# A change to a kernel

A Trainium2 kernel in Tile for eight cores. Each change is traced through the code before it is run; then its result is given, and at the end why.

## The inputs

From the reference program:

~~~python
kernel_name = 'mk_cond_resid_d4_seqx_r2_62f061'
~~~

The reference program's inputs, by name, type and shape, before any split over the cores:

~~~text
x: bfloat16 [2, 2048, 512]
cond_1024: bfloat16 [2, 512]
L0_cond_Wx: bfloat16 [512, 512]
L0_cond_Wh: bfloat16 [512, 512]
L0_cond_b: bfloat16 [512]
L2_cond_W_ih: bfloat16 [512, 512]
L2_cond_W_hh: bfloat16 [512, 512]
L2_cond_b_ih: bfloat16 [512]
L2_cond_b_hh: bfloat16 [512]
L3_cond_Wz: bfloat16 [1024, 512]
L3_cond_bz: bfloat16 [512]
L3_cond_Wr: bfloat16 [1024, 512]
L3_cond_br: bfloat16 [512]
L3_cond_Wh: bfloat16 [1024, 512]
L3_cond_bh: bfloat16 [512]
L3_cond_Wp: bfloat16 [512, 512]
L3_cond_bp: bfloat16 [512]
~~~

## The kernel

This version passes the check below.

~~~python
import concourse.bass as bass
from concourse import mybir
from concourse.masks import make_identity
AF = mybir.ActivationFunctionType
OP = mybir.AluOpType
BF = mybir.dt.bfloat16
F32 = mybir.dt.float32
S = 8
NCH = 32
NB = NCH + 2
NA = NCH + 4
W0 = 15
W3 = 9
def input_shard_spec():
    return {}
def kernel(tc, ins, outs):
    nc = tc.nc
    out = outs[0]
    x = ins["x"]
    with (
        tc.sbuf_pool(name="w", bufs=1) as wp,
        tc.sbuf_pool(name="s", bufs=2) as sp,
        tc.psum_pool(name="ps", bufs=2) as pp,
    ):
        def urgent():
            return tc.high_priority(offset=100000)
        warm = wp.tile([128, 1], F32, name="warm")
        nc.vector.memset(warm[:], 0.0)
        nc.scalar.activation(warm[:], warm[:], AF.Sigmoid)
        pid = nc.sync.partition_id()
        gpid = nc.gpsimd.partition_id()
        def load_w(name, kt, eng):
            t = wp.tile([128, kt, 512], BF, name="w_" + name)
            eng.dma_start(out=t[:], in_=ins[name].rearrange("(k p) n -> p k n", p=128))
            return t
        xin = []
        hin = wp.tile([48, 512], BF, name="hin")
        for b in range(2):
            for hf in range(2):
                t = wp.tile([128, 512], BF, name=f"xin{b}{hf}")
                nc.sync.dma_start(out=t[:], in_=x[b, bass.ds(pid * 256 + 128 * hf, 128), :])
                xin.append((b, hf, t))
        for b in range(2):
            nc.sync.dma_start(
                out=hin[24 * b:24 * b + 24, :],
                in_=x[b, bass.ds((pid * 256 + 2048 - 24) % 2048, 24), :],
            )
        wx = load_w("L0_cond_Wx", 4, nc.gpsimd)
        rows = wp.tile([36, 128], BF, name="rows")
        nc.scalar.dma_start(out=rows[0:8, :], in_=ins["cond_1024"].rearrange("b (k p) -> (b k) p", p=128))
        bias_names = ["L0_cond_b", "L2_cond_b_ih", "L2_cond_b_hh", "L3_cond_bz", "L3_cond_br", "L3_cond_bh", "L3_cond_bp"]
        for i, n in enumerate(bias_names):
            nc.scalar.dma_start(out=rows[8 + 4 * i:12 + 4 * i, :], in_=ins[n].rearrange("(k p) -> k p", p=128))
        wh = load_w("L0_cond_Wh", 4, nc.sync)
        wih = load_w("L2_cond_W_ih", 4, nc.sync)
        condb = wp.tile([128, 2, 512], BF, name="condb")
        nc.sync.dma_start(out=condb[:], in_=ins["cond_1024"].rearrange("(o b) d -> o b d", o=1).broadcast_to([128, 2, 512]))
        whh = load_w("L2_cond_W_hh", 4, nc.sync)
        wz = load_w("L3_cond_Wz", 8, nc.sync)
        wc = load_w("L3_cond_Wh", 8, nc.sync)
        wr = load_w("L3_cond_Wr", 8, nc.sync)
        wpp = load_w("L3_cond_Wp", 4, nc.sync)
        ident = wp.tile([128, 128], BF, name="ident")
        make_identity(nc, ident[:])
        tab = wp.tile([128, 8], F32, name="tab")
        nc.gpsimd.memset(tab[:], 1.0)
        nc.gpsimd.memset(tab[:, 0:1], 0.0)
        nm = wp.tile([128, 1], F32, name="nm")
        nc.gpsimd.tensor_copy(nm[:], tab[:, bass.ds(gpid, 1)])
        X = wp.tile([128, S, 4, 2, NA], BF, name="X")
        nc.gpsimd.memset(X[:, :, :, :, NA - 1], 0.0)
        pst = pp.tile([128, 4, 48], BF, name="pst", tag="c", bufs=1)
        for k in range(4):
            nc.tensor.transpose(pst[:, k, :], hin[:, 128 * k:128 * k + 128], ident[0:48, 0:48])
        for b in range(2):
            nc.vector.tensor_copy(
                X[:, :, :, b, 0:3].rearrange("p s k c -> p k c s"),
                pst[:, :, 24 * b:24 * b + 24].rearrange("p k (c s) -> p k c s", s=S),
            )
        for i, (b, hf, t) in enumerate(xin):
            pst = pp.tile([128, 4, 128], BF, name="pst2", tag="b")
            for k in range(4):
                nc.tensor.transpose(pst[:, k, :], t[:, 128 * k:128 * k + 128], ident[:])
            dst = X[:, :, :, b, 3 + 16 * hf:19 + 16 * hf].rearrange("p s k c -> p k c s")
            src = pst[:].rearrange("p k (c s) -> p k c s", s=S)
            if i % 2 == 0:
                nc.vector.tensor_copy(dst, src)
            else:
                nc.scalar.copy(dst, src)
        cps = pp.tile([128, 40], BF, name="cps", tag="c", bufs=1)
        nc.tensor.transpose(cps[:, 0:36], rows[0:36, :], ident[0:36, 0:36])
        colsf = wp.tile([128, 36], F32, name="colsf")
        nc.vector.tensor_copy(colsf[:], cps[:, 0:36])
        condkb = colsf[:, 0:8].rearrange("p (b k) -> p k b", k=4)
        b0, bih, bhh, bz, br, bh, bp = [colsf[:, 8 + 4 * i:12 + 4 * i] for i in range(7)]
        h0m = wp.tile([128, 4, 2], F32, name="h0m")
        pm = wp.tile([128, 1], F32, name="pm")
        nc.vector.tensor_scalar(pm[:], nm[:], -1.0, 1.0, OP.mult, OP.add)
        nc.vector.tensor_scalar(h0m[:], condkb, pm[:], None, OP.mult)
        condbc = wp.tile([128, 4, 2, 128], BF, name="condbc")
        nc.gpsimd.tensor_copy(condbc[:], condkb.unsqueeze(3).broadcast_to([128, 4, 2, 128]))
        bpb = wp.tile([128, 4, 64], BF, name="bpb")
        nc.gpsimd.tensor_copy(bpb[:], bp.unsqueeze(2).broadcast_to([128, 4, 64]))
        wihT = wp.tile([128, 4, 512], BF, name="wihT")
        hterm = wp.tile([128, 4, 2], F32, name="hterm")
        junk = wp.tile([128, 512], F32, name="junk")
        bsum = wp.tile([128, 4], F32, name="bsum")
        def prep_l2():
            for k in range(4):
                ps = pp.tile([128, 4, 128], BF, name="wps", tag="c", bufs=1)
                for m in range(4):
                    nc.tensor.transpose(ps[:, m, :], wih[:, m, 128 * k:128 * k + 128], ident[:])
                nc.vector.tensor_copy(wihT[:, k, :], ps[:].rearrange("p m q -> p (m q)"))
            for m in range(4):
                for b in range(2):
                    nc.vector.scalar_tensor_tensor(junk[:], whh[:, m, :], 1.0, condb[:, b, :], OP.mult, OP.mult, accum_out=hterm[:, m, b:b + 1])
            nc.vector.tensor_tensor(bsum[:], bih, bhh, OP.add)
            nc.vector.tensor_tensor(hterm[:], hterm[:], bsum[:].unsqueeze(2).broadcast_to([128, 4, 2]), OP.add)
        H0 = wp.tile([128, S, 4, 2, NB], BF, name="H0")
        X3 = wp.tile([128, S, 4, 2, NB], BF, name="X3")
        XP = wp.tile([128, S, 3, 4, 2, NB], BF, name="XP")
        biases = [br, bz, bh]
        gw = [wr, wz, wc]
        def mid(o):
            j = W0 + o
            x1 = sp.tile([128, 4, 2, NB], BF, name="x1")
            nc.gpsimd.tensor_tensor(x1[:], X[:, j % S, :, :, j // S:j // S + NB], H0[:, o], OP.add)
            lg = pp.tile([128, 2, NB], F32, name="lg", tag="c", bufs=1)
            for b in range(2):
                for k in range(4):
                    nc.tensor.matmul(lg[:, b], condbc[:, k, b, :], x1[:, k, b, :], start=(k == 0), stop=(k == 3))
            l0 = sp.tile([128, NB], F32, name="l0")
            nc.vector.tensor_copy(l0[:], lg[:, 0])
            mx = sp.tile([128, NB], F32, name="mx")
            nc.vector.tensor_tensor(mx[:], l0[:], lg[:, 1], OP.max)
            a = sp.tile([128, 2, NB], F32, name="a")
            nc.vector.tensor_tensor(a[:], lg[:], mx[:].unsqueeze(1).broadcast_to([128, 2, NB]), OP.subtract)
            d = sp.tile([128, NB], F32, name="d")
            nc.vector.tensor_tensor(d[:], a[:, 0], a[:, 1], OP.subtract)
            wt = sp.tile([128, 2, NB], F32, name="wt")
            nc.scalar.activation(wt[:, 0], d[:], AF.Sigmoid, scale=512.0 ** -0.5)
            nc.scalar.activation(wt[:, 1], d[:], AF.Sigmoid, scale=-(512.0 ** -0.5))
            x2 = sp.tile([128, 4, 2, NB], BF, name="x2")
            nc.vector.scalar_tensor_tensor(
                x2[:].rearrange("p k b c -> p k (b c)"),
                wt[:].rearrange("p b c -> p (b c)").unsqueeze(1).broadcast_to([128, 4, 2 * NB]), 1.0,
                x1[:].rearrange("p k b c -> p k (b c)"), OP.add, OP.mult)
            ps = pp.tile([128, 4, 2, NB], F32, name="l2ps", tag="b")
            for m in range(4):
                for k in range(4):
                    nc.tensor.matmul(ps[:, m], wihT[:, k, 128 * m:128 * m + 128], x2[:, k], start=(k == 0), stop=(k == 3))
            t2 = sp.tile([128, 4, 2, NB], F32, name="t2")
            nc.vector.tensor_tensor(t2[:], ps[:], hterm[:].unsqueeze(3).broadcast_to([128, 4, 2, NB]), OP.add)
            t3 = sp.tile([128, 4, 2, NB], BF, name="t3")
            nc.scalar.activation(t3[:], t2[:], AF.Tanh)
            nc.gpsimd.tensor_tensor(X3[:, o], x2[:], t3[:], OP.add)
        def gates(o):
            for g in (1, 2, 0):
                ps = pp.tile([128, 4, 2, NB], F32, name="xpps", tag="b")
                for m in range(4):
                    for k in range(4):
                        nc.tensor.matmul(ps[:, m], gw[g][:, k, 128 * m:128 * m + 128], X3[:, o, k], start=(k == 0), stop=(k == 3))
                if g == 0:
                    for m in range(4):
                        nc.scalar.activation(XP[:, o, g, m], ps[:, m], AF.Identity, bias=biases[g][:, m:m + 1])
                else:
                    nc.vector.tensor_tensor(
                        XP[:, o, g].rearrange("p k b c -> p k (b c)"), ps[:].rearrange("p k b c -> p k (b c)"),
                        biases[g].unsqueeze(2).broadcast_to([128, 4, 2 * NB]), OP.add)
        XW = wp.tile([128, S, 4, 2, NA], BF, name="XW")
        def xw_slot(s):
            ps = pp.tile([128, 4, 2, NA], F32, name="xwps", tag="b")
            for m in range(4):
                for k in range(4):
                    nc.tensor.matmul(ps[:, m], wx[:, k, 128 * m:128 * m + 128], X[:, s, k], start=(k == 0), stop=(k == 3))
            nc.vector.tensor_tensor(
                XW[:, s].rearrange("p k b c -> p k (b c)"), ps[:].rearrange("p k b c -> p k (b c)"),
                b0.unsqueeze(2).broadcast_to([128, 4, 2 * NA]), OP.add)
        ws0 = wp.tile([128, 4, 2, NB], BF, name="ws0")
        def override(st, col):
            v = st[:, :, :, col]
            nc.vector.scalar_tensor_tensor(v, v, nm[:], h0m[:], OP.mult, OP.add)
        def start(rhs, n):
            hv = []
            for hf in range(2):
                ps = pp.tile([128, 2, 2, n], F32, name=f"r{hf}")
                hv.append(ps)
                nc.tensor.matmul(ps[:], ident[:], rhs[:, 2 * hf:2 * hf + 2], start=True, stop=False)
            return hv
        def mms(hv, w, k0, src, order):
            left = [2, 2]
            n = {0: 0, 1: 0}
            for kk, m in order:
                n[m // 2] += 1
                for k in (2 * kk, 2 * kk + 1):
                    nc.tensor.matmul(hv[m // 2][:, m % 2], w[:, k0 + k, 128 * m:128 * m + 128], src[:, k],
                                     start=False, stop=(n[m // 2] == 4 and k % 2 == 1))
        FAST = [(0, 0), (0, 1), (1, 0), (1, 1), (0, 2), (0, 3), (1, 2), (1, 3)]
        MIX = [(0, 0), (0, 1), (0, 2), (1, 0), (1, 1), (0, 3), (1, 2), (1, 3)]
        WIDE = [(0, 0), (0, 1), (0, 2), (0, 3), (1, 0), (1, 1), (1, 2), (1, 3)]
        prev = None
        for j in range(W0 + S):
            s, c = j % S, j // S
            if j < S:
                xw_slot(s)
            if j == 2:
                prep_l2()
            with urgent():
                if j == W0 - 1:
                    cur = ws0[:]
                elif j >= W0:
                    cur = H0[:, j - W0]
                else:
                    stt = sp.tile([128, 4, 2, NB], BF, name="st0")
                    cur = stt[:]
                if prev is None:
                    nc.scalar.activation(cur, XW[:, s, :, :, c:c + NB], AF.Tanh)
                else:
                    hv = start(XW[:, s, :, :, c:c + NB], NB)
                    mms(hv, wh, 0, prev, MIX)
                    for hf in range(2):
                        nc.scalar.activation(cur[:, 2 * hf:2 * hf + 2], hv[hf][:], AF.Tanh)
                if j == 7:
                    override(cur, 2)
                if j == 15:
                    override(cur, 1)
            prev = cur
            if j >= W0:
                mid(j - W0)
                gates(j - W0)
        def prop(h, dst):
            hv = start(bpb[:].rearrange("p k (b c) -> p k b c", b=2), NCH)
            mms(hv, wpp, 0, h, FAST)
            for hf in range(2):
                nc.scalar.activation(dst[:, 2 * hf:2 * hf + 2], hv[hf][:], AF.Tanh)
        ws3 = wp.tile([128, 4, 2, NCH], BF, name="ws3")
        e3 = wp.tile([128, 4, 2, NCH], BF, name="e3")
        every = [wp.tile([128, 8, 512], BF, name=f"every{q}") for q in range(4)]
        mine = [wp.tile([128, 512], BF, name=f"mine{q}") for q in range(4)]
        h = None
        ycat = None
        with tc.collective(replica_groups=[list(range(8))], shared_outs=[e[:] for e in every], sems=4) as cc:
            for j in range(W3 + S):
                o, c = j % S, j // S
                s = (S - W3 + j) % S
                xp = XP[:, o, :, :, :, c:c + NCH]
                with urgent():
                    hn = sp.tile([128, 4, 2, NCH], BF, name="h")
                    if h is None:
                        z = sp.tile([128, 4, 2, NCH], BF, name="z")
                        cd = sp.tile([128, 4, 2, NCH], BF, name="cd")
                        nc.scalar.activation(z[:], xp[:, 1], AF.Sigmoid)
                        nc.scalar.activation(cd[:], xp[:, 2], AF.Tanh)
                        nc.vector.tensor_tensor(hn[:], z[:], cd[:], OP.mult)
                    else:
                        rv = start(xp[:, 0], NCH)
                        mms(rv, wr, 4, h, FAST)
                        zp = pp.tile([128, 4, 2, NCH], F32, name="zp", bufs=1)
                        nc.tensor.matmul(zp[:], ident[:], xp[:, 1], start=True, stop=False)
                        for m in range(4):
                            for k in range(4):
                                nc.tensor.matmul(zp[:, m], wz[:, 4 + k, 128 * m:128 * m + 128], h[:, k], start=False, stop=(k == 3 and m == 3))
                        cv = start(xp[:, 2], NCH)
                        r = sp.tile([128, 4, 2, NCH], BF, name="r")
                        rh = sp.tile([128, 4, 2, NCH], BF, name="rh")
                        for hf in range(2):
                            q = slice(2 * hf, 2 * hf + 2)
                            nc.scalar.activation(r[:, q], rv[hf][:], AF.Sigmoid)
                            nc.vector.tensor_tensor(rh[:, q], r[:, q], h[:, q], OP.mult)
                        z = sp.tile([128, 4, 2, NCH], BF, name="z")
                        nc.scalar.activation(z[:], zp[:], AF.Sigmoid)
                        zh = sp.tile([128, 4, 2, NCH], BF, name="zh")
                        u = sp.tile([128, 4, 2, NCH], BF, name="u")
                        nc.vector.tensor_tensor(zh[:], z[:], h[:], OP.mult)
                        nc.vector.tensor_tensor(u[:], h[:], zh[:], OP.subtract)
                        mms(cv, wc, 4, rh[:], WIDE)
                        cd = sp.tile([128, 4, 2, NCH], BF, name="cd")
                        zc = sp.tile([128, 4, 2, NCH], BF, name="zc")
                        for hf in range(2):
                            q = slice(2 * hf, 2 * hf + 2)
                            nc.scalar.activation(cd[:, q], cv[hf][:], AF.Tanh)
                            nc.vector.tensor_tensor(zc[:, q], z[:, q], cd[:, q], OP.mult)
                            nc.vector.tensor_tensor(hn[:, q], u[:, q], zc[:, q], OP.add)
                    hl = hn[:]
                    h = hl
                    if s % 4 == 3:
                        if j == W3 + S - 1:
                            dst = e3[:]
                        elif j == W3 - 1:
                            dst = ws3[:]
                        else:
                            t = sp.tile([128, 4, 2, NCH], BF, name="hp")
                            dst = t[:]
                        prop(h, dst)
                        h = dst
                        if j == 0:
                            override(h, 1)
                        if j == 8:
                            override(h, 0)
                if j >= W3:
                    if s % 2 == 0:
                        ycat = sp.tile([128, 4, 2, 2, NCH], BF, name="ycat")
                    nc.gpsimd.tensor_tensor(ycat[:, :, s % 2], X3[:, o, :, :, c:c + NCH], hl, OP.add)
                    if s % 2 == 1:
                        q = s // 2
                        yp = pp.tile([128, 512], BF, name="yp", tag="c", bufs=1)
                        for k in range(4):
                            nc.tensor.transpose(yp[:, 128 * k:128 * k + 128], ycat[:, k].rearrange("p s b c -> p (s b c)"), ident[:])
                        nc.vector.tensor_copy(mine[q][:], yp[:])
                        cc.remote_dma_broadcast_einops(every[q][:], mine[q][:], remote_sem=cc.sems[q], repeat="R p f -> S p R f")
                        cc.wait_inc(cc.sems[q], 16, acquire=[every[q][:]])
        outv = out.rearrange("b (r c s) d -> b s c r d", c=NCH, s=S)
        for q in range(4):
            for s2 in range(2):
                for b in range(2):
                    p0 = 64 * s2 + 32 * b
                    nc.sync.dma_start(out=outv[b, 2 * q + s2], in_=every[q][p0:p0 + 32, :, :])
~~~

## The check

Each version is built for the chip and then run in the instruction-level simulator with its race detector on. The run must end, and the outputs must be finite and agree with the reference within bounds. A version can fail by a data race, a semaphore race, a deadlock, NaN or inf, wrong values, a read of memory that it has not written, or a refusal by the build. The simulator fills memory that was never written with NaN and refuses most reads of bytes that still belong to an earlier tile. Tile gives a tile its slot at its first write; tiles of one tag take their slots in the order in which the code first writes them, while other ready work may be reordered; a deadlock over slots is found when the kernel is built.

## Change 1, to the kernel above

~~~diff
--- before.py
+++ after.py
@@ -24,15 +24,16 @@
     ):
         def urgent():
             return tc.high_priority(offset=100000)
+        def load_w(name, kt, eng):
+            t = wp.tile([128, kt, 512], BF, name="w_" + name)
+            eng.dma_start(out=t[:], in_=ins[name].rearrange("(k p) n -> p k n", p=128))
+            return t
+        wx = load_w("L0_cond_Wx", 4, nc.scalar)
         warm = wp.tile([128, 1], F32, name="warm")
         nc.vector.memset(warm[:], 0.0)
         nc.scalar.activation(warm[:], warm[:], AF.Sigmoid)
         pid = nc.sync.partition_id()
         gpid = nc.gpsimd.partition_id()
-        def load_w(name, kt, eng):
-            t = wp.tile([128, kt, 512], BF, name="w_" + name)
-            eng.dma_start(out=t[:], in_=ins[name].rearrange("(k p) n -> p k n", p=128))
-            return t
         xin = []
         hin = wp.tile([48, 512], BF, name="hin")
         for b in range(2):
@@ -45,17 +46,18 @@
                 out=hin[24 * b:24 * b + 24, :],
                 in_=x[b, bass.ds((pid * 256 + 2048 - 24) % 2048, 24), :],
             )
-        wx = load_w("L0_cond_Wx", 4, nc.gpsimd)
-        rows = wp.tile([36, 128], BF, name="rows")
-        nc.scalar.dma_start(out=rows[0:8, :], in_=ins["cond_1024"].rearrange("b (k p) -> (b k) p", p=128))
-        bias_names = ["L0_cond_b", "L2_cond_b_ih", "L2_cond_b_hh", "L3_cond_bz", "L3_cond_br", "L3_cond_bh", "L3_cond_bp"]
-        for i, n in enumerate(bias_names):
-            nc.scalar.dma_start(out=rows[8 + 4 * i:12 + 4 * i, :], in_=ins[n].rearrange("(k p) -> k p", p=128))
+        rowsa = wp.tile([12, 128], BF, name="rowsa")
+        nc.sync.dma_start(out=rowsa[8:12, :], in_=ins["L0_cond_b"].rearrange("(k p) -> k p", p=128))
         wh = load_w("L0_cond_Wh", 4, nc.sync)
+        nc.sync.dma_start(out=rowsa[0:8, :], in_=ins["cond_1024"].rearrange("b (k p) -> (b k) p", p=128))
         wih = load_w("L2_cond_W_ih", 4, nc.sync)
         condb = wp.tile([128, 2, 512], BF, name="condb")
         nc.sync.dma_start(out=condb[:], in_=ins["cond_1024"].rearrange("(o b) d -> o b d", o=1).broadcast_to([128, 2, 512]))
         whh = load_w("L2_cond_W_hh", 4, nc.sync)
+        rowsb = wp.tile([24, 128], BF, name="rowsb")
+        bias_names = ["L2_cond_b_ih", "L2_cond_b_hh", "L3_cond_bz", "L3_cond_br", "L3_cond_bh", "L3_cond_bp"]
+        for i, n in enumerate(bias_names):
+            nc.sync.dma_start(out=rowsb[4 * i:4 * i + 4, :], in_=ins[n].rearrange("(k p) -> k p", p=128))
         wz = load_w("L3_cond_Wz", 8, nc.sync)
         wc = load_w("L3_cond_Wh", 8, nc.sync)
         wr = load_w("L3_cond_Wr", 8, nc.sync)
@@ -69,7 +71,7 @@
         nc.gpsimd.tensor_copy(nm[:], tab[:, bass.ds(gpid, 1)])
         X = wp.tile([128, S, 4, 2, NA], BF, name="X")
         nc.gpsimd.memset(X[:, :, :, :, NA - 1], 0.0)
-        pst = pp.tile([128, 4, 48], BF, name="pst", tag="c", bufs=1)
+        pst = pp.tile([128, 4, 48], BF, name="pst", tag="b")
         for k in range(4):
             nc.tensor.transpose(pst[:, k, :], hin[:, 128 * k:128 * k + 128], ident[0:48, 0:48])
         for b in range(2):
@@ -87,75 +89,113 @@
                 nc.vector.tensor_copy(dst, src)
             else:
                 nc.scalar.copy(dst, src)
-        cps = pp.tile([128, 40], BF, name="cps", tag="c", bufs=1)
-        nc.tensor.transpose(cps[:, 0:36], rows[0:36, :], ident[0:36, 0:36])
         colsf = wp.tile([128, 36], F32, name="colsf")
-        nc.vector.tensor_copy(colsf[:], cps[:, 0:36])
+        cps = pp.tile([128, 12], BF, name="cps", tag="b")
+        nc.tensor.transpose(cps[:], rowsa[:], ident[0:12, 0:12])
+        nc.vector.tensor_copy(colsf[:, 0:12], cps[:])
         condkb = colsf[:, 0:8].rearrange("p (b k) -> p k b", k=4)
         b0, bih, bhh, bz, br, bh, bp = [colsf[:, 8 + 4 * i:12 + 4 * i] for i in range(7)]
         h0m = wp.tile([128, 4, 2], F32, name="h0m")
         pm = wp.tile([128, 1], F32, name="pm")
-        nc.vector.tensor_scalar(pm[:], nm[:], -1.0, 1.0, OP.mult, OP.add)
-        nc.vector.tensor_scalar(h0m[:], condkb, pm[:], None, OP.mult)
+        nc.gpsimd.tensor_scalar(pm[:], nm[:], -1.0, 1.0, OP.mult, OP.add)
+        nc.gpsimd.tensor_scalar(h0m[:], condkb, pm[:], None, OP.mult)
         condbc = wp.tile([128, 4, 2, 128], BF, name="condbc")
         nc.gpsimd.tensor_copy(condbc[:], condkb.unsqueeze(3).broadcast_to([128, 4, 2, 128]))
-        bpb = wp.tile([128, 4, 64], BF, name="bpb")
-        nc.gpsimd.tensor_copy(bpb[:], bp.unsqueeze(2).broadcast_to([128, 4, 64]))
+        bpb = wp.tile([128, 4, 2, NCH], BF, name="bpb")
+        H0 = wp.tile([128, S, 4, 2, NB], BF, name="H0")
+        X3 = wp.tile([128, S, 4, 2, NB], BF, name="X3")
+        XP = wp.tile([128, S, 3, 4, 2, NB], BF, name="XP")
+        XW = wp.tile([128, S, 4, 2, NA], BF, name="XW")
         wihT = wp.tile([128, 4, 512], BF, name="wihT")
         hterm = wp.tile([128, 4, 2], F32, name="hterm")
         junk = wp.tile([128, 512], F32, name="junk")
         bsum = wp.tile([128, 4], F32, name="bsum")
-        def prep_l2():
-            for k in range(4):
-                ps = pp.tile([128, 4, 128], BF, name="wps", tag="c", bufs=1)
+        ws0 = wp.tile([128, 4, 2, NB], BF, name="ws0")
+        ws3 = wp.tile([128, 4, 2, NCH], BF, name="ws3")
+        e3 = wp.tile([128, 4, 2, NCH], BF, name="e3")
+        every = [wp.tile([128, 8, 512], BF, name=f"every{q}") for q in range(4)]
+        mine = [wp.tile([128, 512], BF, name=f"mine{q}") for q in range(4)]
+        biases = [br, bz, bh]
+        gw = [wr, wz, wc]
+        def xw_piece(s):
+            def go():
+                ps = pp.tile([128, 4, 2, NA], F32, name="xwps", tag="b")
+                for m in range(4):
+                    for k in range(4):
+                        nc.tensor.matmul(ps[:, m], wx[:, k, 128 * m:128 * m + 128], X[:, s, k], start=(k == 0), stop=(k == 3))
+                nc.vector.tensor_tensor(
+                    XW[:, s].rearrange("p k b c -> p k (b c)"), ps[:].rearrange("p k b c -> p k (b c)"),
+                    b0.unsqueeze(2).broadcast_to([128, 4, 2 * NA]), OP.add)
+            return [go]
+        def wih_piece(k):
+            def go():
+                ps = pp.tile([128, 4, 128], BF, name="wps", tag="b")
                 for m in range(4):
                     nc.tensor.transpose(ps[:, m, :], wih[:, m, 128 * k:128 * k + 128], ident[:])
                 nc.vector.tensor_copy(wihT[:, k, :], ps[:].rearrange("p m q -> p (m q)"))
-            for m in range(4):
+            return [go]
+        def hterm_piece(m):
+            def go():
                 for b in range(2):
                     nc.vector.scalar_tensor_tensor(junk[:], whh[:, m, :], 1.0, condb[:, b, :], OP.mult, OP.mult, accum_out=hterm[:, m, b:b + 1])
-            nc.vector.tensor_tensor(bsum[:], bih, bhh, OP.add)
-            nc.vector.tensor_tensor(hterm[:], hterm[:], bsum[:].unsqueeze(2).broadcast_to([128, 4, 2]), OP.add)
-        H0 = wp.tile([128, S, 4, 2, NB], BF, name="H0")
-        X3 = wp.tile([128, S, 4, 2, NB], BF, name="X3")
-        XP = wp.tile([128, S, 3, 4, 2, NB], BF, name="XP")
-        biases = [br, bz, bh]
-        gw = [wr, wz, wc]
-        def mid(o):
+            return [go]
+        def cols_piece():
+            def go():
+                cps = pp.tile([128, 24], BF, name="cpsb", tag="b")
+                nc.tensor.transpose(cps[:], rowsb[:], ident[0:24, 0:24])
+                nc.vector.tensor_copy(colsf[:, 12:36], cps[:])
+                nc.gpsimd.tensor_copy(bpb[:].rearrange("p k b c -> p k (b c)"), bp.unsqueeze(2).broadcast_to([128, 4, 2 * NCH]))
+                nc.vector.tensor_tensor(bsum[:], bih, bhh, OP.add)
+                nc.vector.tensor_tensor(hterm[:], hterm[:], bsum[:].unsqueeze(2).broadcast_to([128, 4, 2]), OP.add)
+            return [go]
+        x1s, x2s, wts = {}, {}, {}
+        def logit_piece(o):
             j = W0 + o
-            x1 = sp.tile([128, 4, 2, NB], BF, name="x1")
-            nc.gpsimd.tensor_tensor(x1[:], X[:, j % S, :, :, j // S:j // S + NB], H0[:, o], OP.add)
-            lg = pp.tile([128, 2, NB], F32, name="lg", tag="c", bufs=1)
-            for b in range(2):
-                for k in range(4):
-                    nc.tensor.matmul(lg[:, b], condbc[:, k, b, :], x1[:, k, b, :], start=(k == 0), stop=(k == 3))
-            l0 = sp.tile([128, NB], F32, name="l0")
-            nc.vector.tensor_copy(l0[:], lg[:, 0])
-            mx = sp.tile([128, NB], F32, name="mx")
-            nc.vector.tensor_tensor(mx[:], l0[:], lg[:, 1], OP.max)
-            a = sp.tile([128, 2, NB], F32, name="a")
-            nc.vector.tensor_tensor(a[:], lg[:], mx[:].unsqueeze(1).broadcast_to([128, 2, NB]), OP.subtract)
-            d = sp.tile([128, NB], F32, name="d")
-            nc.vector.tensor_tensor(d[:], a[:, 0], a[:, 1], OP.subtract)
-            wt = sp.tile([128, 2, NB], F32, name="wt")
-            nc.scalar.activation(wt[:, 0], d[:], AF.Sigmoid, scale=512.0 ** -0.5)
-            nc.scalar.activation(wt[:, 1], d[:], AF.Sigmoid, scale=-(512.0 ** -0.5))
-            x2 = sp.tile([128, 4, 2, NB], BF, name="x2")
-            nc.vector.scalar_tensor_tensor(
-                x2[:].rearrange("p k b c -> p k (b c)"),
-                wt[:].rearrange("p b c -> p (b c)").unsqueeze(1).broadcast_to([128, 4, 2 * NB]), 1.0,
-                x1[:].rearrange("p k b c -> p k (b c)"), OP.add, OP.mult)
-            ps = pp.tile([128, 4, 2, NB], F32, name="l2ps", tag="b")
-            for m in range(4):
-                for k in range(4):
-                    nc.tensor.matmul(ps[:, m], wihT[:, k, 128 * m:128 * m + 128], x2[:, k], start=(k == 0), stop=(k == 3))
-            t2 = sp.tile([128, 4, 2, NB], F32, name="t2")
-            nc.vector.tensor_tensor(t2[:], ps[:], hterm[:].unsqueeze(3).broadcast_to([128, 4, 2, NB]), OP.add)
-            t3 = sp.tile([128, 4, 2, NB], BF, name="t3")
-            nc.scalar.activation(t3[:], t2[:], AF.Tanh)
-            nc.gpsimd.tensor_tensor(X3[:, o], x2[:], t3[:], OP.add)
-        def gates(o):
-            for g in (1, 2, 0):
+            def go():
+                x1 = x1s[o]
+                lg = pp.tile([128, 2, NB], F32, name="lg", tag="b")
+                for b in range(2):
+                    for k in range(4):
+                        nc.tensor.matmul(lg[:, b], condbc[:, k, b, :], x1[:, k, b, :], start=(k == 0), stop=(k == 3))
+                l0 = sp.tile([128, NB], F32, name="l0")
+                nc.vector.tensor_copy(l0[:], lg[:, 0])
+                mx = sp.tile([128, NB], F32, name="mx")
+                nc.vector.tensor_tensor(mx[:], l0[:], lg[:, 1], OP.max)
+                a = sp.tile([128, 2, NB], F32, name="a")
+                nc.vector.tensor_tensor(a[:], lg[:], mx[:].unsqueeze(1).broadcast_to([128, 2, NB]), OP.subtract)
+                d = sp.tile([128, NB], F32, name="d")
+                nc.vector.tensor_tensor(d[:], a[:, 0], a[:, 1], OP.subtract)
+                wts[o] = d
+            def go2():
+                d = wts[o]
+                wt = sp.tile([128, 2, NB], F32, name="wt")
+                nc.scalar.activation(wt[:, 0], d[:], AF.Sigmoid, scale=512.0 ** -0.5)
+                nc.scalar.activation(wt[:, 1], d[:], AF.Sigmoid, scale=-(512.0 ** -0.5))
+                x2 = sp.tile([128, 4, 2, NB], BF, name="x2", bufs=3)
+                x2s[o] = x2
+                nc.vector.scalar_tensor_tensor(
+                    x2[:].rearrange("p k b c -> p k (b c)"),
+                    wt[:].rearrange("p b c -> p (b c)").unsqueeze(1).broadcast_to([128, 4, 2 * NB]), 1.0,
+                    x1s[o][:].rearrange("p k b c -> p k (b c)"), OP.add, OP.mult)
+            return [go, go2]
+        t2s = {}
+        def l2_piece(o):
+            def go():
+                x2 = x2s[o]
+                ps = pp.tile([128, 4, 2, NB], F32, name="l2ps", tag="b")
+                for m in range(4):
+                    for k in range(4):
+                        nc.tensor.matmul(ps[:, m], wihT[:, k, 128 * m:128 * m + 128], x2[:, k], start=(k == 0), stop=(k == 3))
+                t2 = sp.tile([128, 4, 2, NB], F32, name="t2")
+                t2s[o] = t2
+                nc.vector.tensor_tensor(t2[:], ps[:], hterm[:].unsqueeze(3).broadcast_to([128, 4, 2, NB]), OP.add)
+            def go2():
+                t3 = sp.tile([128, 4, 2, NB], BF, name="t3")
+                nc.scalar.activation(t3[:], t2s[o][:], AF.Tanh)
+                nc.gpsimd.tensor_tensor(X3[:, o], x2s[o][:], t3[:], OP.add)
+            return [go, go2]
+        def gate_piece(o, g):
+            def go():
                 ps = pp.tile([128, 4, 2, NB], F32, name="xpps", tag="b")
                 for m in range(4):
                     for k in range(4):
@@ -167,16 +207,31 @@
                     nc.vector.tensor_tensor(
                         XP[:, o, g].rearrange("p k b c -> p k (b c)"), ps[:].rearrange("p k b c -> p k (b c)"),
                         biases[g].unsqueeze(2).broadcast_to([128, 4, 2 * NB]), OP.add)
-        XW = wp.tile([128, S, 4, 2, NA], BF, name="XW")
-        def xw_slot(s):
-            ps = pp.tile([128, 4, 2, NA], F32, name="xwps", tag="b")
-            for m in range(4):
-                for k in range(4):
-                    nc.tensor.matmul(ps[:, m], wx[:, k, 128 * m:128 * m + 128], X[:, s, k], start=(k == 0), stop=(k == 3))
-            nc.vector.tensor_tensor(
-                XW[:, s].rearrange("p k b c -> p k (b c)"), ps[:].rearrange("p k b c -> p k (b c)"),
-                b0.unsqueeze(2).broadcast_to([128, 4, 2 * NA]), OP.add)
-        ws0 = wp.tile([128, 4, 2, NB], BF, name="ws0")
+            return [go]
+        late = []
+        def run(*pieces):
+            now = list(late)
+            late.clear()
+            for st in now:
+                st[0]()
+                if st[1:]:
+                    late.append(st[1:])
+            for pc in pieces:
+                pc[0]()
+                if pc[1:]:
+                    late.append(pc[1:])
+        queue = []
+        for o in range(S + 2):
+            if o < S:
+                queue.append(("lg", o, logit_piece(o)))
+            if 0 <= o - 1 < S:
+                queue.append(("l2", o - 1, l2_piece(o - 1)))
+            if 0 <= o - 2 < S:
+                for g in (1, 2, 0):
+                    queue.append(("xp", o - 2, gate_piece(o - 2, g)))
+        def hook(n):
+            got = [queue.pop(0)[2] for _ in range(min(n, len(queue)))]
+            run(*got)
         def override(st, col):
             v = st[:, :, :, col]
             nc.vector.scalar_tensor_tensor(v, v, nm[:], h0m[:], OP.mult, OP.add)
@@ -187,8 +242,14 @@
                 hv.append(ps)
                 nc.tensor.matmul(ps[:], ident[:], rhs[:, 2 * hf:2 * hf + 2], start=True, stop=False)
             return hv
+        def startz(rhs):
+            hv = []
+            for hf in range(2):
+                ps = pp.tile([128, 2, 2, NCH], F32, name=f"z{hf}", bufs=1)
+                hv.append(ps)
+                nc.tensor.matmul(ps[:], ident[:], rhs[:, 2 * hf:2 * hf + 2], start=True, stop=False)
+            return hv
         def mms(hv, w, k0, src, order):
-            left = [2, 2]
             n = {0: 0, 1: 0}
             for kk, m in order:
                 n[m // 2] += 1
@@ -198,14 +259,16 @@
         FAST = [(0, 0), (0, 1), (1, 0), (1, 1), (0, 2), (0, 3), (1, 2), (1, 3)]
         MIX = [(0, 0), (0, 1), (0, 2), (1, 0), (1, 1), (0, 3), (1, 2), (1, 3)]
         WIDE = [(0, 0), (0, 1), (0, 2), (0, 3), (1, 0), (1, 1), (1, 2), (1, 3)]
-        prev = None
-        for j in range(W0 + S):
-            s, c = j % S, j // S
-            if j < S:
-                xw_slot(s)
-            if j == 2:
-                prep_l2()
-            with urgent():
+        ET = mybir.EngineType
+        with tc.manual_schedule(engines={ET.PE, ET.Activation, ET.DVE}):
+            run(xw_piece(0))
+            run(xw_piece(1))
+            prev = None
+            nxt = None
+            N0 = W0 + S
+            def in0(j):
+                return XW[:, j % S, :, :, j // S:j // S + NB]
+            for j in range(N0):
                 if j == W0 - 1:
                     cur = ws0[:]
                 elif j >= W0:
@@ -214,77 +277,101 @@
                     stt = sp.tile([128, 4, 2, NB], BF, name="st0")
                     cur = stt[:]
                 if prev is None:
-                    nc.scalar.activation(cur, XW[:, s, :, :, c:c + NB], AF.Tanh)
+                    nc.scalar.activation(cur, in0(0), AF.Tanh)
                 else:
-                    hv = start(XW[:, s, :, :, c:c + NB], NB)
-                    mms(hv, wh, 0, prev, MIX)
+                    mms(nxt, wh, 0, prev, MIX)
                     for hf in range(2):
-                        nc.scalar.activation(cur[:, 2 * hf:2 * hf + 2], hv[hf][:], AF.Tanh)
+                        nc.scalar.activation(cur[:, 2 * hf:2 * hf + 2], nxt[hf][:], AF.Tanh)
                 if j == 7:
                     override(cur, 2)
                 if j == 15:
                     override(cur, 1)
-            prev = cur
-            if j >= W0:
-                mid(j - W0)
-                gates(j - W0)
-        def prop(h, dst):
-            hv = start(bpb[:].rearrange("p k (b c) -> p k b c", b=2), NCH)
-            mms(hv, wpp, 0, h, FAST)
-            for hf in range(2):
-                nc.scalar.activation(dst[:, 2 * hf:2 * hf + 2], hv[hf][:], AF.Tanh)
-        ws3 = wp.tile([128, 4, 2, NCH], BF, name="ws3")
-        e3 = wp.tile([128, 4, 2, NCH], BF, name="e3")
-        every = [wp.tile([128, 8, 512], BF, name=f"every{q}") for q in range(4)]
-        mine = [wp.tile([128, 512], BF, name=f"mine{q}") for q in range(4)]
-        h = None
-        ycat = None
-        with tc.collective(replica_groups=[list(range(8))], shared_outs=[e[:] for e in every], sems=4) as cc:
-            for j in range(W3 + S):
-                o, c = j % S, j // S
-                s = (S - W3 + j) % S
-                xp = XP[:, o, :, :, :, c:c + NCH]
-                with urgent():
-                    hn = sp.tile([128, 4, 2, NCH], BF, name="h")
+                if j >= W0:
+                    o = j - W0
+                    x1 = sp.tile([128, 4, 2, NB], BF, name="x1", bufs=4)
+                    x1s[o] = x1
+                    nc.gpsimd.tensor_tensor(x1[:], X[:, j % S, :, :, j // S:j // S + NB], cur, OP.add)
+                if j + 2 < S:
+                    run(xw_piece(j + 2))
+                elif j in (6, 7, 8, 9):
+                    run(hterm_piece(j - 6))
+                elif j in (10, 11, 12, 13):
+                    run(wih_piece(j - 10))
+                elif j == 14:
+                    run(cols_piece())
+                if j + 1 < N0:
+                    nxt = start(in0(j + 1), NB)
+                prev = cur
+                if j >= W0 + 2:
+                    hook(1 if j < W0 + 4 else 2)
+            while queue and not (queue[0][0] == "xp" and queue[0][1] >= 1):
+                hook(1)
+            def prop(h, dst):
+                hv = start(bpb[:], NCH)
+                mms(hv, wpp, 0, h, FAST)
+                for hf in range(2):
+                    nc.scalar.activation(dst[:, 2 * hf:2 * hf + 2], hv[hf][:], AF.Tanh)
+            def gin(j, g):
+                return XP[:, j % S, g, :, :, j // S:j // S + NCH]
+            N3 = W3 + S
+            h = None
+            ycat = None
+            ypend = []
+            rv = zv = cv = None
+            with tc.collective(replica_groups=[list(range(8))], shared_outs=[e[:] for e in every], sems=4) as cc:
+                for j in range(N3):
+                    o, c = j % S, j // S
+                    s = (S - W3 + j) % S
+                    hn = sp.tile([128, 4, 2, NCH], BF, name="h", bufs=3)
+                    halves = [slice(0, 2), slice(2, 4)]
                     if h is None:
                         z = sp.tile([128, 4, 2, NCH], BF, name="z")
                         cd = sp.tile([128, 4, 2, NCH], BF, name="cd")
-                        nc.scalar.activation(z[:], xp[:, 1], AF.Sigmoid)
-                        nc.scalar.activation(cd[:], xp[:, 2], AF.Tanh)
-                        nc.vector.tensor_tensor(hn[:], z[:], cd[:], OP.mult)
+                        nc.scalar.activation(z[:], gin(0, 1), AF.Sigmoid)
+                        nc.scalar.activation(cd[:], gin(0, 2), AF.Tanh)
+                        for q in halves:
+                            nc.vector.tensor_tensor(hn[:, q], z[:, q], cd[:, q], OP.mult)
                     else:
-                        rv = start(xp[:, 0], NCH)
                         mms(rv, wr, 4, h, FAST)
-                        zp = pp.tile([128, 4, 2, NCH], F32, name="zp", bufs=1)
-                        nc.tensor.matmul(zp[:], ident[:], xp[:, 1], start=True, stop=False)
-                        for m in range(4):
-                            for k in range(4):
-                                nc.tensor.matmul(zp[:, m], wz[:, 4 + k, 128 * m:128 * m + 128], h[:, k], start=False, stop=(k == 3 and m == 3))
-                        cv = start(xp[:, 2], NCH)
                         r = sp.tile([128, 4, 2, NCH], BF, name="r")
                         rh = sp.tile([128, 4, 2, NCH], BF, name="rh")
-                        for hf in range(2):
-                            q = slice(2 * hf, 2 * hf + 2)
+                        for hf, q in enumerate(halves):
                             nc.scalar.activation(r[:, q], rv[hf][:], AF.Sigmoid)
                             nc.vector.tensor_tensor(rh[:, q], r[:, q], h[:, q], OP.mult)
+                        mms(zv, wz, 4, h, FAST)
                         z = sp.tile([128, 4, 2, NCH], BF, name="z")
-                        nc.scalar.activation(z[:], zp[:], AF.Sigmoid)
-                        zh = sp.tile([128, 4, 2, NCH], BF, name="zh")
+                        w = sp.tile([128, 4, 2, NCH], BF, name="w")
                         u = sp.tile([128, 4, 2, NCH], BF, name="u")
-                        nc.vector.tensor_tensor(zh[:], z[:], h[:], OP.mult)
-                        nc.vector.tensor_tensor(u[:], h[:], zh[:], OP.subtract)
+                        for hf, q in enumerate(halves):
+                            nc.scalar.activation(z[:, q], zv[hf][:], AF.Sigmoid)
+                            nc.scalar.activation(w[:, q], zv[hf][:], AF.Sigmoid, scale=-1.0)
+                            nc.vector.tensor_tensor(u[:, q], w[:, q], h[:, q], OP.mult)
+                        hook(1)
                         mms(cv, wc, 4, rh[:], WIDE)
                         cd = sp.tile([128, 4, 2, NCH], BF, name="cd")
                         zc = sp.tile([128, 4, 2, NCH], BF, name="zc")
-                        for hf in range(2):
-                            q = slice(2 * hf, 2 * hf + 2)
+                        for hf, q in enumerate(halves):
                             nc.scalar.activation(cd[:, q], cv[hf][:], AF.Tanh)
                             nc.vector.tensor_tensor(zc[:, q], z[:, q], cd[:, q], OP.mult)
+                        for q in halves:
                             nc.vector.tensor_tensor(hn[:, q], u[:, q], zc[:, q], OP.add)
                     hl = hn[:]
+                    if j >= W3:
+                        if s % 2 == 0:
+                            ycat = sp.tile([128, 4, 2, 2, NCH], BF, name="ycat")
+                        nc.gpsimd.tensor_tensor(ycat[:, :, s % 2], X3[:, o, :, :, c:c + NCH], hl, OP.add)
+                        if s % 2 == 1:
+                            def send(q=s // 2, ycat=ycat):
+                                yp = pp.tile([128, 512], BF, name="yp", tag="b")
+                                for k in range(4):
+                                    nc.tensor.transpose(yp[:, 128 * k:128 * k + 128], ycat[:, k].rearrange("p s b c -> p (s b c)"), ident[:])
+                                nc.vector.tensor_copy(mine[q][:], yp[:])
+                                cc.remote_dma_broadcast_einops(every[q][:], mine[q][:], remote_sem=cc.sems[q], repeat="R p f -> S p R f")
+                                cc.wait_inc(cc.sems[q], 16, acquire=[every[q][:]])
+                            ypend.append(send)
                     h = hl
                     if s % 4 == 3:
-                        if j == W3 + S - 1:
+                        if j == N3 - 1:
                             dst = e3[:]
                         elif j == W3 - 1:
                             dst = ws3[:]
@@ -297,18 +384,21 @@
                             override(h, 1)
                         if j == 8:
                             override(h, 0)
-                if j >= W3:
-                    if s % 2 == 0:
-                        ycat = sp.tile([128, 4, 2, 2, NCH], BF, name="ycat")
-                    nc.gpsimd.tensor_tensor(ycat[:, :, s % 2], X3[:, o, :, :, c:c + NCH], hl, OP.add)
-                    if s % 2 == 1:
-                        q = s // 2
-                        yp = pp.tile([128, 512], BF, name="yp", tag="c", bufs=1)
-                        for k in range(4):
-                            nc.tensor.transpose(yp[:, 128 * k:128 * k + 128], ycat[:, k].rearrange("p s b c -> p (s b c)"), ident[:])
-                        nc.vector.tensor_copy(mine[q][:], yp[:])
-                        cc.remote_dma_broadcast_einops(every[q][:], mine[q][:], remote_sem=cc.sems[q], repeat="R p f -> S p R f")
-                        cc.wait_inc(cc.sems[q], 16, acquire=[every[q][:]])
+                    if j + 1 < N3:
+                        while queue and any(t == "xp" and i <= j + 1 for t, i, _ in queue):
+                            hook(1)
+                        rv = start(gin(j + 1, 0), NCH)
+                        hook(3)
+                        while queue and queue[0][0] == "xp" and queue[0][1] <= j + 2:
+                            hook(1)
+                        if ypend and s % 2 == 0:
+                            ypend.pop(0)()
+                        zv = startz(gin(j + 1, 1))
+                        cv = start(gin(j + 1, 2), NCH)
+                    else:
+                        while ypend:
+                            ypend.pop(0)()
+                hook(len(queue))
         outv = out.rearrange("b (r c s) d -> b s c r d", c=NCH, s=S)
         for q in range(4):
             for s2 in range(2):
~~~

### Trace

1. Hunks in order.
- `load_w` moves up, and `wx` is now loaded from `nc.scalar` before `warm`.
- `rows` splits into `rowsa` [12,128] and `rowsb` [24,128], both loaded from sync.
- `pst` and `cps` move to PSUM tag `b`, and `colsf` is filled in two parts.
- `pm` and `h0m` move to gpsimd, and `bpb` becomes [128,4,2,32].
- `prep_l2`, `mid`, `gates` and `xw_slot` become pieces run by `run`, `late`, `queue` and `hook`. `x1` gets bufs=4 and `x2` bufs=3.
- `startz` uses tags `z0`, `z1` (bufs=1) in place of `zp`.
- Both recurrences sit inside `tc.manual_schedule(engines={PE, Activation, DVE})`, with starts issued one step ahead. `w` = sigmoid(-z logits) replaces `zh`, and `send` is delayed.

2. PSUM banks. Tag `b` holds 2, `r0` and `r1` hold 2 each, `z0` and `z1` 1 each: 8 in all. No `tag="c"` remains, because `pst`, `cps`, `wps`, `lg` and `yp` all say `tag="b"`. The largest `b` tile is `xwps`, 4·2·36·4 = 1152 bytes, inside one 2 KiB bank. The eight banks of the Trainium skill's PSUM page are exactly filled. SBUF growth is a few small tiles.

3. Columns. `rowsa[8:12]` holds L0_cond_b and `rowsa[0:8]` the conditions, so transposing into `colsf[:, 0:12]` gives `condkb` at 0:8 and `b0` at 8:12. `rowsb` takes six biases, b_ih, b_hh, bz, br, bh, bp, at rows 0 to 23. They land in `colsf[:, 12:36]`, matching the views `8 + 4 * i` for i = 1 to 6. Counts 12 and 24 are even, so the paired bf16 transpose writes are whole words. Are `bz`, `bp` or `hterm` read before `cols_piece` at j=14? The first `l2` piece runs at j=19, the first gate at j=20, and `prop` comes later. `hterm_piece(0..3)` at j=6 to 9 precedes the bias add. Nothing is read unwritten here.

4. Gpsimd operands. `nc.gpsimd.tensor_scalar(h0m[:], condkb, pm[:], None, OP.mult)` reads SBUF only: `colsf`, `pm`. The `bpb` copy also reads `colsf`, never `cps`. The engine's PSUM ban is not touched, and every core works within its own partitions. Shapes [128,4,2] agree.

5. Layer 0 loop. Before it, XW[0] and XW[1] are made; step j makes XW[j+2] for j=0 to 5. Step j=0 starts `in0(1)`, which exists. Step 6 starts `in0(7)`, made at j=5. At j=7, `in0(8)` is slot 0, columns 1 to 34. At j=21, `in0(22)` is slot 6, columns 2 to 35, the memset column included. The start is now before `override` of `cur`, but it only reads XW. `mms` then reads the overridden `prev`. In `r0`, start j+1 takes the slot that step j-1's tanh released. `st0` slot j replaces j-2, last read by step j-1's matmuls. No cycle.

6. Hooks by hand. j=17: lg0. j=18: lg0's second stage, then lg1. j=19: lg1's second, then l2_0 and lg2. j=20: l2_0's second and lg2's second, then l2_1 and the first gate of xp0. X3[0] is already issued. j=21: l2_1's second, then the other two gates of xp0. j=22: lg3 and l2_2, with x2[2] made at j=20. The queue head is now xp1, so the `while queue and not (...)` loop stops at once.

7. `x1` with bufs=4. x1[4] at j=19 reuses x1[0], whose last reader was issued at j=18. x1[5] and x1[6] reuse slots read at j=19 and j=20. x1[7] at j=22 reuses x1[3], whose readers, lg3 and its second stage, come later in the code. Could that be a slot deadlock? The writer is on gpsimd, which is not among the manual engines. lg3's second stage needs d, x1[3] and x2[0]'s slot. X3[0] frees that slot, and its add is written before x1[7]. On DVE, the work ahead of it needs `z`, `cd`, `prop` and `h0m`, none waiting on x1[7] or on a later gpsimd instruction. So the wait ends even if gpsimd runs in code order. lg7, the reader of x1[7], comes at phase-two j=3.

8. Phase two queue. At j=0, z and cd read XP[0] gates 1 and 2, finished in step 6. The `any(... i <= j + 1)` loop runs xp1; `hook(3)` gives lg4, l2_3 and xp2's first gate, then two more for xp2. j=1: lg5, then l2_4 and xp3. j=2: lg6, l2_5, xp4. j=3: lg7, l2_6, xp5. j=4: l2_7, xp6. j=5: xp7. Does any gate share a run with its own l2? Five places separate l2_k from xp_k in the middle and four at the end, while a run takes at most three. Does lg's second stage always precede its l2? At j=1, l2_4 finds x2[4] from the single hooks of j=0. x2[3] reuses x2[0], x2[4] x2[1], x2[5] x2[2]; each X3 add precedes. The suspicion fails on counts.

9. Recurrence PSUM. The `r` sequence is rv, cv, optional prop, next rv, next cv. A prop takes the slot that the sigmoid read released; next rv takes cv's after its tanh; next cv takes prop's. `startz` for j+1 follows both activations reading `zv`. All waits point backward. Each start writes its whole bank first, so has_written bits are set before the adding matmuls, and r0, r1, z0, z1 are separate banks. ACT reading half 0 and PE writing half 1 do not share a bank.

10. Values. `u` = sigmoid(-a)·h equals h − z·h, since XP already holds the bias; then hn = u + z·cd. `mms(zv, wz, 4, h, FAST)` covers all m and k with weight rows 4 to 7. j=8 still overrides column 0 of ws3, j=0 column 1 of its `hp` tile. j=16 writes e3, unused as before. `ycat` uses `hl`, unpropagated, as before.

11. Sends. s=1, 3, 5 append; they pop at s=2, 4, 6, and s=7 pops in the `else`. `send(q=s // 2, ycat=ycat)` binds at definition. The third ycat tile, first written at s=4, reuses the first, whose transposes were issued at s=2. X3 is complete after phase-two j=4, before the first ycat add at j=9. Each `remote_dma_broadcast_einops` precedes its `wait_inc`, semaphores are per q, and every `mine[q]` is written once. The `hn` tile has three slots, and its gpsimd reader needs only X3 and ycat. The engine carrying `wait_inc` and the body of `manual_schedule` are not printed; the lines show no inverted order.

12. Forecast. No fault closes. The riskiest access is x1[7] waiting on later readers of x1[3]; the engine set `{ET.PE, ET.Activation, ET.DVE}` leaves gpsimd free, and lg3 needs nothing from x1[7]. What remains is an unseen builder check. The version is expected to pass.

Verdict before the run: it passes the check (chance of passing: 85 in 100).

### Result

The version passed the check.

## Why change 1 passed

A near version read memory that it had not written, or went out of bounds:

~~~text
concourse.bass_interp.WorkerFailure: Worker process crashed during simulation: 1 (exit code 1), 2 (exit code 1), 3 (exit code 1), 4 (exit code 1), 5 (exit code 1), 6 (exit code 1), 7 (exit code 1), 8 (exit code 1)
Worker 1 raised RuntimeError: Attempt to read data for sbuf tensor XP_205 (id: 34) accessed memory that's uninitialized
(The other workers' errors are in this exception's `raised`, and on stderr.)
~~~

From that version to this one:

~~~diff
--- before.py
+++ after.py
@@ -386,6 +386,8 @@
                             override(h, 0)
                     if j + 1 < N3:
+                        while queue and any(t == "xp" and i <= j + 1 for t, i, _ in queue):
+                            hook(1)
                         rv = start(gin(j + 1, 0), NCH)
-                        hook(3 if j > 0 else 1)
+                        hook(3)
                         while queue and queue[0][0] == "xp" and queue[0][1] <= j + 2:
                             hook(1)
~~~

The weakest place is the first trip of the second recurrence. Layer 0 ends with `while queue and not (queue[0][0] == "xp" and queue[0][1] >= 1)`, which stops with xp1's three gates still queued. At j=0, `rv = start(gin(j + 1, 0), NCH)` reads XP[:, 1, 0]. Gates are queued `for g in (1, 2, 0)`, so gate 0 is the last of the three. The line that keeps the order is `while queue and any(t == "xp" and i <= j + 1 for t, i, _ in queue)`: it runs all three xp1 gates before `rv`. Later trips find the needed slot already produced.

The near version lacks that loop and has `hook(3 if j > 0 else 1)` after `rv`. Its first xp1 gate, and the rest through the `<= j + 2` loop, are issued only after the matmul that reads gate 0. The message says `XP_205` was read while uninitialized. It names no index, so XP[1] gate 0 is likely, not stated.

The rule comes from the message: a read like this matmul's, of SBUF bytes never written, is refused. The code shows the order. A read written before its producer has no earlier write to depend on. The changed hook count alone comes after `rv`, so it cannot protect that read; that variant was not run.

On a chip. No chip run of this version is shown, and a pass in the simulator leaves that open.

The trace in hindsight. The forecast was right. Step 8 decided it: "The `any(... i <= j + 1)` loop runs xp1". It never says that `rv` reads gate 0 on the next line, so the closing is partial, and step 12 names x1[7] as the riskiest access instead.

One count in step 8 is false: "four at the end". Between l2_6 and xp6's first gate stand four entries, but between l2_7 and xp7's only three (xp6's gates). At the start, l2_0 and xp0 have two between (lg2, l2_1). The conclusion survives, since those pieces still fall in different runs.

Two more sentences are false but harmless. Step 5 says "The start is now before `override` of `cur`", yet `nxt = start(in0(j + 1), NB)` stands below both `override` calls of the step, so that order did not change. Step 9 says "Each start writes its whole bank first", yet a start writes 544 bytes (NB columns) or 512 bytes (NCH columns) of a 2 KiB bank. Those bytes cover every column that the adding matmuls address, so the sums are right.

Steps 7 and 11 lean on the unprinted body of `manual_schedule`. The pass settles their doubts about sends and waits in the simulator only; the doubt about a slot deadlock was settled when the kernel was built. Step 11 also speaks of "The engine carrying `wait_inc`", but by default that call only announces a coming count and holds no engine; later accesses to the buffers in `acquire=` wait for that count.

To carry over. When producers become a queue drained by count and a consumer is issued one step ahead, find for the first trip the exact piece that writes what it reads, and check that it is popped in an earlier line.
